# Reordering the score matmuls for the row maxima on the tensor engine, with a plain three-bank PSUM rotation

A Trainium2 kernel in raw Bass, reviewed for correctness before it was run.

## The reference

~~~python
import numpy as np
import jax
import jax.numpy as jnp
def _softmax(x, axis=-1):
    return jax.nn.softmax(x, axis=axis)
def _gelu(x):
    return jax.nn.gelu(x, approximate=True)
def _silu(x):
    return jax.nn.silu(x)
def _sigmoid(x):
    return jax.nn.sigmoid(x)
def _layernorm(x, axis=-1, eps=1e-05):
    m = jnp.mean(x, axis=axis, keepdims=True)
    v = jnp.var(x, axis=axis, keepdims=True)
    return (x - m) / jnp.sqrt(v + eps)
def _scatter_add(tgt, idx, src, axis=0):
    return tgt.at[idx].add(src)
def _segment_sum(src, seg, n):
    return jax.ops.segment_sum(src, seg, n)
kernel_name = 'mk_xattn_ffn_d1_seqx_r8_f3c8b1'
def setup_inputs(seed: int=0):
    np.random.seed(seed)
    _w = jnp.asarray
    def _rec_inputs():
        import jax
        import jax.numpy as jnp
        _rk = jax.random.key(seed)
        x = -0.0002928 + 1 * jax.random.normal(jax.random.fold_in(_rk, 1), (64, 64, 256), jnp.float32)
        _lenS = 64 - jax.random.randint(jax.random.fold_in(_rk, 7), (64,), 0, max(1, 64 // 4) + 1, jnp.int32)
        _lenS2 = 64 - jax.random.randint(jax.random.fold_in(_rk, 8), (64,), 0, max(1, 64 // 4) + 1, jnp.int32)
        _ctx_2048P = jax.random.normal(jax.random.fold_in(_rk, 11), (64, 16, 256), jnp.float32)
        _ctx_2048c = jax.random.dirichlet(jax.random.fold_in(_rk, 511), 0.3 * jnp.ones((16,), jnp.float32), (64, 64))
        _ctx_2048t = jnp.einsum('bsk,bkd->bsd', _ctx_2048c, _ctx_2048P)
        _ctx_2048t = _ctx_2048t * jax.lax.rsqrt(jnp.mean(jnp.square(_ctx_2048t)) + 1e-12) * 0.953939
        ctx_2048 = -1.39393e-06 + 0.999914 * (_ctx_2048t + 0.3 * jax.random.normal(jax.random.fold_in(_rk, 611), (64, 64, 256), jnp.float32))
        return (x, ctx_2048)
    x, ctx_2048 = _rec_inputs()
    def _L0_xattn_setup():
        import math
        import jax, jax.numpy as jnp
        import numpy as np
        N_HEADS = 8
        CHANNELS = 64
        K_CH = CHANNELS // N_HEADS
        THETA = 10000.0
        def _rope_freqs(length, dim):
            inv_freq = 1.0 / THETA ** (jnp.arange(0, dim, 2, dtype=jnp.float32) / dim)
            f = jnp.arange(length, dtype=jnp.float32)[:, None] * inv_freq[None, :]
            return jnp.concatenate([f, f], axis=-1)
        def _apply_rotary(pos, t):
            half = t.shape[-1] // 2
            rot = jnp.concatenate([-t[..., half:], t[..., :half]], axis=-1)
            return t * jnp.cos(pos) + rot * jnp.sin(pos)
        def _proj(inp, W, b):
            return jnp.einsum('oc,bct->bot', W, inp) + b[None, :, None]
        key = jax.random.key(seed)
        ks = jax.random.split(key, 10)
        B, C, T = (4, CHANNELS, 256)
        bound = math.sqrt(6.0 / (C + C))
        def w(k):
            return jax.random.uniform(k, (C, C), jnp.float32, -bound, bound)
        return {'x': jax.random.normal(ks[0], (B, C, T), jnp.float32), 'c': jax.random.normal(ks[1], (B, C, T), jnp.float32), 'Wq': w(ks[2]), 'bq': jnp.zeros((C,), jnp.float32), 'Wk': w(ks[3]), 'bk': jnp.zeros((C,), jnp.float32), 'Wv': w(ks[4]), 'bv': jnp.zeros((C,), jnp.float32), 'Wo': w(ks[5]), 'bo': jnp.zeros((C,), jnp.float32)}
    _L0_xattn_all = _L0_xattn_setup()
    _L0_xattn_in = {k: v for k, v in _L0_xattn_all.items() if k in ('Wq', 'bq', 'Wk', 'bk', 'Wv', 'bv', 'Wo', 'bo')}
    del _L0_xattn_all
    def _L0_ffn_setup():
        import jax, jax.numpy as jnp
        import numpy as np
        TOPK = 2
        NORM_TOPK = True
        SCALE = 1.0
        EPS = 1e-09
        key = jax.random.key(seed)
        ks = jax.random.split(key, 9)
        h, i, E = (256, 128, 16)
        std = 0.02
        return {'x': jax.random.normal(ks[0], (1, 256, h), jnp.float32), 'Wr': jax.random.normal(ks[1], (E, h), jnp.float32) * std, 'bias': jnp.zeros((E,), jnp.float32), 'Wg': jax.random.normal(ks[2], (E, h, i), jnp.float32) * std, 'Wu': jax.random.normal(ks[3], (E, h, i), jnp.float32) * std, 'Wd': jax.random.normal(ks[4], (E, i, h), jnp.float32) * std, 'sWg': jax.random.normal(ks[5], (h, i), jnp.float32) * std, 'sWu': jax.random.normal(ks[6], (h, i), jnp.float32) * std, 'sWd': jax.random.normal(ks[7], (i, h), jnp.float32) * std}
    _L0_ffn_all = _L0_ffn_setup()
    _L0_ffn_in = {k: v for k, v in _L0_ffn_all.items() if k in ('Wr', 'bias', 'Wg', 'Wu', 'Wd', 'sWg', 'sWu', 'sWd')}
    del _L0_ffn_all
    return {'x': x, 'ctx_2048': ctx_2048, 'L0_xattn_Wq': _L0_xattn_in['Wq'], 'L0_xattn_bq': _L0_xattn_in['bq'], 'L0_xattn_Wk': _L0_xattn_in['Wk'], 'L0_xattn_bk': _L0_xattn_in['bk'], 'L0_xattn_Wv': _L0_xattn_in['Wv'], 'L0_xattn_bv': _L0_xattn_in['bv'], 'L0_xattn_Wo': _L0_xattn_in['Wo'], 'L0_xattn_bo': _L0_xattn_in['bo'], 'L0_ffn_Wr': _L0_ffn_in['Wr'], 'L0_ffn_bias': _L0_ffn_in['bias'], 'L0_ffn_Wg': _L0_ffn_in['Wg'], 'L0_ffn_Wu': _L0_ffn_in['Wu'], 'L0_ffn_Wd': _L0_ffn_in['Wd'], 'L0_ffn_sWg': _L0_ffn_in['sWg'], 'L0_ffn_sWu': _L0_ffn_in['sWu'], 'L0_ffn_sWd': _L0_ffn_in['sWd']}
def reference(x, ctx_2048, L0_xattn_Wq, L0_xattn_bq, L0_xattn_Wk, L0_xattn_bk, L0_xattn_Wv, L0_xattn_bv, L0_xattn_Wo, L0_xattn_bo, L0_ffn_Wr, L0_ffn_bias, L0_ffn_Wg, L0_ffn_Wu, L0_ffn_Wd, L0_ffn_sWg, L0_ffn_sWu, L0_ffn_sWd):
    import jax
    import jax.numpy as jnp
    def _L0_xattn_ref(x, c, Wq, bq, Wk, bk, Wv, bv, Wo, bo):
        import math
        import jax, jax.numpy as jnp
        import numpy as np
        N_HEADS = 8
        CHANNELS = 64
        K_CH = CHANNELS // N_HEADS
        THETA = 10000.0
        def _rope_freqs(length, dim):
            inv_freq = 1.0 / THETA ** (jnp.arange(0, dim, 2, dtype=jnp.float32) / dim)
            f = jnp.arange(length, dtype=jnp.float32)[:, None] * inv_freq[None, :]
            return jnp.concatenate([f, f], axis=-1)
        def _apply_rotary(pos, t):
            half = t.shape[-1] // 2
            rot = jnp.concatenate([-t[..., half:], t[..., :half]], axis=-1)
            return t * jnp.cos(pos) + rot * jnp.sin(pos)
        def _proj(inp, W, b):
            return jnp.einsum('oc,bct->bot', W, inp) + b[None, :, None]
        b, _, t_t = x.shape
        t_s = c.shape[2]
        q_emb = _rope_freqs(t_t, K_CH)
        k_emb = _rope_freqs(t_s, K_CH)
        def split_heads(t):
            return t.reshape(b, N_HEADS, K_CH, t.shape[2]).transpose(0, 1, 3, 2)
        q = split_heads(_proj(x, Wq, bq))
        k = split_heads(_proj(c, Wk, bk))
        v = split_heads(_proj(c, Wv, bv))
        q = _apply_rotary(q_emb, q)
        k = _apply_rotary(k_emb, k)
        scores = jnp.einsum('bhtc,bhsc->bhts', q, k) / math.sqrt(K_CH)
        p_attn = jax.nn.softmax(scores, axis=-1)
        out = jnp.einsum('bhts,bhsc->bhtc', p_attn, v)
        out = out.transpose(0, 1, 3, 2).reshape(b, N_HEADS * K_CH, t_t)
        return _proj(out, Wo, bo)
    def _L0_ffn_ref(x, Wr, bias, Wg, Wu, Wd, sWg, sWu, sWd):
        import jax, jax.numpy as jnp
        import numpy as np
        TOPK = 2
        NORM_TOPK = True
        SCALE = 1.0
        EPS = 1e-09
        b, s, h = x.shape
        E = Wr.shape[0]
        xt = x.reshape(b * s, h)
        logits = xt @ Wr.T + bias
        probs = jax.nn.softmax(logits, axis=-1)
        topk_val, topk_idx = jax.lax.top_k(probs, TOPK)
        if NORM_TOPK:
            w = topk_val / (jnp.sum(topk_val, axis=-1, keepdims=True) + EPS)
        else:
            w = topk_val
        w = w * SCALE
        g = jnp.einsum('th,ehi->tei', xt, Wg)
        u = jnp.einsum('th,ehi->tei', xt, Wu)
        y = jnp.einsum('tei,eih->teh', jax.nn.silu(g) * u, Wd)
        oh = jax.nn.one_hot(topk_idx, E, dtype=x.dtype)
        routed = jnp.einsum('tke,tk,teh->th', oh, w, y)
        shared = jax.nn.silu(xt @ sWg) * (xt @ sWu) @ sWd
        return (routed + shared).reshape(b, s, h)
    x = x + _L0_xattn_ref(_layernorm(x, axis=-1), ctx_2048, L0_xattn_Wq, L0_xattn_bq, L0_xattn_Wk, L0_xattn_bk, L0_xattn_Wv, L0_xattn_bv, L0_xattn_Wo, L0_xattn_bo)
    x = x + _L0_ffn_ref(_layernorm(x, axis=-1), L0_ffn_Wr, L0_ffn_bias, L0_ffn_Wg, L0_ffn_Wu, L0_ffn_Wd, L0_ffn_sWg, L0_ffn_sWu, L0_ffn_sWd)
    return x
_drawn_inputs = setup_inputs
def setup_inputs(seed=0):
    import zlib
    import numpy as np
    out = dict(_drawn_inputs(seed))
    spreads = {'L0_xattn_bq': (0.0, 0.1),
     'L0_xattn_bk': (0.0, 0.676),
     'L0_xattn_bv': (0.0, 0.389),
     'L0_xattn_bo': (0.0, 0.333),
     'L0_ffn_bias': (0.0, 0.8)}
    factors = {'L0_ffn_Wr': 7.57,
     'L0_ffn_Wg': 7.009,
     'L0_ffn_Wu': 6.93,
     'L0_ffn_Wd': 6.93,
     'L0_ffn_sWg': 5.048,
     'L0_ffn_sWu': 4.928,
     'L0_ffn_sWd': 4.959}
    for name, (base, spread) in spreads.items():
        noise = np.random.default_rng([zlib.crc32(name.encode()), seed]).standard_normal(out[name].shape)
        drawn = base * np.exp(spread * noise) if base else spread * noise
        out[name] = jnp.asarray(drawn.astype(out[name].dtype))
    for name, factor in factors.items():
        out[name] = (out[name] * factor).astype(out[name].dtype)
    return out
~~~

## The kernel before

This version passed the check below.

Parts that the change does not touch are left out, as marked.

~~~python
import itertools
from contextlib import ExitStack
import concourse.bass as bass
from concourse import mybir
ALU = mybir.AluOpType
ACT = mybir.ActivationFunctionType
AX = mybir.AxisListType
F32 = mybir.dt.float32
BF16 = mybir.dt.bfloat16
I32 = mybir.dt.int32
class Step:
    def __init__(self, r, i=None, turn=4):
        self.r, self.i, self.turn = r, i, turn
    def batch(self, off=0):
        return self.r + off if self.i is None else self.turn * self.i + (self.r + off)
    def pair(self, off=0):
        h = (self.r + off) // 2
        return h if self.i is None else self.turn // 2 * self.i + h
    def mod(self, n, off=0):
        return (self.r + off) % n
    def odd_pair(self, off=0):
        return (self.r + off) // 2 % 2
    def value(self, per_batch, add):
        v = per_batch * self.r + add
        return v if self.i is None else (self.turn * per_batch) * self.i + v
    def pairs(self, off, per=1, add=0):
        v = per * ((self.r + off) // 2) + add
        return v if self.i is None else (self.turn // 2 * per) * self.i + v
    def turns(self, off, n, per, add=0):
        v = per * ((self.r + off) // n) + add
        return v if self.i is None else (self.turn // n * per) * self.i + v
    def has(self, off, n=64):
        return self.i is not None or 0 <= self.r + off < n
def wait(eng, sem, value, most=None):
    if isinstance(value, int):
        if most is not None:
            value = min(value, most)
        if value <= 0:
            return
    eng.wait_ge(sem, value)
def xattn_moe(nc, x, ctx_in, w6, bias6, rope, ident_in, w_router, b_router, w_gu, w_down,
              shared_gu, shared_down, counts, below, out):
    NB, C, T = 64, 64, 256
    P = 128
    H, D = 8, 8
    ORDER = (0, 2, 4, 6, 1, 3, 5, 7)
    NP = NB // 2
    PARTS = 3
    KR = PARTS * PARTS * D
    MROW = 96
    SCALE = float(D) ** -0.5
    EPS = 1e-5
    E, I = 16, 128
    TT = NP
    NS = 79
    SLOT_NUMBERS = 80
    ROW = T + 4
    BIG = 1024.0
    REGION = 4224
    BLANK = E * REGION
    RING = 12
    GROUP = 4
    SIZES = (4,) * 7 + (2, 2)
    GROUPS = len(SIZES)
    W = GROUP * E
    NC = GROUPS * E
# ... lines 67 to 72 left out
    EARLY = 28
    SPOTS = ((64, 3), (64, 5), (64, 7), (65, 3), (65, 6), (66, 3), (67, 4), (68, 1), (68, 4), (68, 6), (69, 1), (69, 4),
# ... lines 75 to 77 left out
    LATE_COPY = 28
    PLACED = [(8 * g + 17, 6) for g in range(6)] + [(62, 6), (66, 4), (69, 2)]
    slots = nc.dram_tensor("slots", (BLANK + P, ROW), F32, kind="Internal").ap()
    results = nc.dram_tensor("results", (2 * TT * P, T), F32, kind="Internal").ap()
    SLOTS = PARTS + 2 * PARTS - 1
    WIDE = 62
    scratch = nc.dram_tensor("parts", (NP, SLOTS, P, T), BF16, kind="Internal").ap()
    with ExitStack() as stack:
        def sb(name, shape, dt=F32):
            return stack.enter_context(nc.sbuf_tensor(name, shape, dt))
        def psum(name):
            return stack.enter_context(nc.psum_tensor(name, [P, 512], F32))
        def sem(name):
            return stack.enter_context(nc.semaphore(name))
        X = sb("X", [P, NP, T])
# ... lines 93 to 115 left out
        QK = sb("QK", [P, 8, H, T], BF16)
        Q = [QK[:, i] for i in range(4)]
        K = [QK[:, 4 + i] for i in range(4)]
        M = sb("M", [P, 2, 2 * H])
# ... lines 120 to 122 left out
        V = [wide[:, 1024 * i:1024 * i + 1024].rearrange("p (s b h e) -> p s b h e", s=2, b=2, h=H) for i in range(2)]
        Pr = [sb(f"Pr{i}", [P, 2 * T]) for i in range(H)]
        Vcols = [wide[:, 1024 * i:1024 * i + 1024] for i in range(2)]
        O = sb("O", [P, T])
        rden = sb("rden", [P, 16])
        On = [sb(f"On{i}", [P, 2, P]) for i in range(2)]
        OT = sb("OT", [P, T])
# ... lines 130 to 146 left out
        LG = sb("LG", [P, TT * E])
        route_sb = sb("route_sb", [P, 6, W])
        CU = sb("CU", [P, GROUPS + 1, W])
# ... lines 150 to 152 left out
        slot = sb("slot", [P, 2, TT], I32)
        small = sb("small", [P, 3, E])
        base, fill_at, ones = small[:, 0], small[:, 1].bitcast(I32), small[:, 2, 0:1]
        total, n_new, le, use = [sb(name, [P, NC]) for name in ("total", "n_new", "le", "use")]
        n_i = sb("n_i", [P, NC], I32)
        n_f, end, at_row = [sb(name, [P, NC + E]) for name in ("n_f", "end", "at_row")]
        slope, taken_by = sb("slope", [P, 2, NC]), sb("taken_by", [P, 2, NC])
        tab_f = sb("tab_f", [P, 4])
        tile_no = sb("tile_no", [P, 2])
        stored = sb("stored", [1, 1])[:]
        table = sb("table", [1, 2, P], I32)
        owner, first_row = table[:, 0], table[:, 1]
        prob = On[0][:, 0, :].rearrange("p (k n) -> p k n", n=TT)
        gate = On[1][:, 1, 0:2 * TT].rearrange("p (k n) -> p k n", n=TT)
        Lm, Le = Pr[4], Pr[5]
        ids_out = sb("ids_out", [P, 8], mybir.dt.int32)
        xg = wide[:].rearrange("p (a t) -> p a t", a=8)
        sg = work[:, 0:2].rearrange("p a b t -> p a (b t)")
        aT = [work[:, 2 + i].rearrange("p b t -> p (b t)") for i in range(2)]
        ar = [OT[:, P * i:P * i + P] for i in range(2)]
        ys = [Pr[n // 2][:, T * (n % 2):T * (n % 2) + T] for n in range(8)]
        pair_in = xT_all[:, 0:24].rearrange("p (m k n) c t -> p m k n (c t)", m=3, k=2, n=4)
        bank_s = [psum(f"bank_s{i}") for i in range(3)]
        bank_st = [psum(f"bank_st{i}") for i in range(2)]
        bank_o = psum("bank_o")
        bank_a = psum("bank_a")
        bank_b = psum("bank_b")
        def bank_of_scores(r, k):
            return (bank_st + bank_s)[(H * (r - WIDE) + k) % 5] if r >= WIDE else bank_st[k % 2]
        tile_bank = (bank_a, bank_b)
        up_bank, mid_bank, down_bank = bank_st, (bank_o, bank_s[2]), bank_s[0:2]
        taken = [((n - 11) % 16 % 3, 1)[(n - 11) % 16 == 15] for n in range(2 * H)]
        S_BANK = (taken[:H], taken[H:])
        S_BACK = [[next(d for d in range(1, 9) if taken[H * m + k - d] == taken[H * m + k]) for k in range(H)]
                  for m in range(2)]
        s_x = [sem(f"s_xin{g}") for g in range(8)]
        s_w = sem("s_w")
        s_zero = sem("s_zero")
        s_pad = sem("s_pad")
        s_padc = sem("s_padc")
        s_wd = sem("s_wd")
        s_ck = [sem(f"s_ck{i}") for i in range(2)]
        s_cv = [sem(f"s_cv{i}") for i in range(2)]
        s_ptw = [sem(f"s_ptw{i}") for i in range(4)]
        s_stk = [sem(f"s_stk{i}") for i in range(4)]
        s_mr = [sem(f"s_mr{i}") for i in range(2)]
        s_st1 = sem("s_st1")
        s_mv1 = sem("s_mv1")
        s_std1 = sem("s_std1")
        s_ln1 = sem("s_ln1")
        s_x0 = sem("s_x0")
        s_x1 = sem("s_x1")
        s_ident = sem("s_ident")
        s_ident_b = sem("s_ident_b")
        s_rstd1 = sem("s_rstd1")
        s_rc1 = sem("s_rc1")
        s_xn = sem("s_xn")
        s_proj = sem("s_proj")
        s_vp = sem("s_vp")
        s_rope = sem("s_rope")
        s_dim = sem("s_dim")
        s_bias = sem("s_bias")
        s_wqk = sem("s_wqk")
        s_turn = sem("s_turn")
        s_rs = sem("s_rs")
        s_qk = sem("s_qk")
# ... lines 219 to 222 left out
        s_S = sem("s_S")
        s_red = sem("s_red")
        s_hi = sem("s_hi")
        s_msp = sem("s_msp")
# ... lines 227 to 292 left out
        FIRST, LAST = -8, 73
        DRAIN = 64
        LOOP = None
# ... lines 296 to 308 left out
        SWAP_APART = 1
        LN1 = (0, 1, 2, 4, 8, 14, 20, 26, 32)
        BY_ROOT = 3
        SCALED = {1: 3, 5: 4, 7: 5, 9: 6, 11: 7}
        BATCHES, NORMED = {-3: (0, 1), -2: ()}, {-6: (0, 1), -4: ()}
        PAD = 64
        MINUS = -1.0058441162109375
        Qf, Kf = [q.bitcast(F32) for q in Q], [k.bitcast(F32) for k in K]
        STORES = {}
# ... lines 318 to 346 left out
        def read_parts(eng, dst, batch, qk_):
            g = scratch[batch // 2]
            rows = [[2 * H * T, PARTS * D], [P * T * qk_, PARTS], [1, H * T]]
            eng.dma_start(dst[0:KR].rearrange("r h t -> r (h t)"),
                          bass.AP(tensor=g.tensor, offset=g.offset + PARTS * P * T * qk_ + batch % 2 * H * T,
                                  ap=rows)).then_inc(s_stk[batch % 4], 16)
        block = stack.enter_context(nc.Block())
        @block.sync
        def _(sp):
# ... lines 356 to 364 left out
            sp.dma_start(tab[:].rearrange("p a t -> p (a t)"),
                         bass.AP(tensor=rope.tensor, offset=rope.offset,
                                 ap=[[H * 2 * T, D], [0, 2 * H], [1, 2 * T]])).then_inc(s_w, 16)
            def alone(sem_, value):
# ... lines 369 to 402 left out
            def step(at):
# ... lines 404 to 410 left out
                if at.r in (17, 21, 25, 29):
                    weights((at.r - 17) // 4)
                if at.i is None and at.r == 60:
                    late_weights()
                if at.i is None and at.r == DRAIN:
                    expert_weights()
                if at.r % 2 == 0 and at.has(8):
# ... lines 418 to 420 left out
                if at.r % 2 == 0 and at.has(4):
                    pair = known(at.pair(4))
                    alone(s_vp, at.pairs(4, add=-1))
                    load(ctx_v, s_cv, at, 4, pair)
                if at.i is None and at.r == -3:
                    sp.wait_ge(s_pad, 3)
                    sp.wait_ge(s_padc, 3)
                    sp.wait_ge(s_zero, 10)
                for batch in BATCHES.get(at.r, (at.r + 3,) if at.has(3) else ()):
                    c, pair = batch % 4, batch // 2
                    alone(s_ptw[2 * (pair % 2)], 16 * (pair // 2 + 1))
# ... lines 432 to 457 left out
            def feed(at):
                if at.has(0, NS):
                    read = known(at.value(1, -7))
                    row = early[at.r] if at.i is None and at.r < 8 else nc.values_load(first_row[0:1, bass.ds(at.batch(), 1)], engines=[mybir.EngineType.SP],
                                         min_val=0, max_val=BLANK,
                                         skip_runtime_bounds_check_because="at most the blank tile's row by its minimum")
# ... lines 464 to 509 left out
        def _(pool):
# ... lines 511 to 563 left out
            def split_maxima(at):
                c = at.mod(2)
                wait(pool, s_red, at.value(8, 24))
                wait(pool, s_TM, at.value(1, 1))
                nc.gpsimd.tensor_tensor(Mb[:, c, 0, :], M[:, c, :], newton[:, 2:3].to_broadcast([P, 2 * H]),
# ... lines 569 to 572 left out
            def step(at):
# ... lines 574 to 584 left out
                if at.r in SCALED:
                    scales(SCALED[at.r])
                for what, g, k, first, end in STORES.get(at.r, ()):
                    if what == "number":
                        number(g, k)
# ... lines 590 to 631 left out
        def _(act):
# ... lines 633 to 657 left out
            def step(at):
# ... lines 659 to 666 left out
                for k in range(H):
# ... lines 668 to 672 left out
                    if at.has(0):
# ... lines 674 to 676 left out
                        nc.scalar.activation(Pr[k][:], bank_of_scores(at.r, k)[:], ACT.Exp, scale=SCALE).then_inc(s_exp, 1)
                    for pair in NORMED.get(at.r, (at.pair(6),) if at.r % 2 == 0 and at.has(6) else ()) if k == 1 else ():
                        p = pair % 2
                        if pair == 1:
# ... lines 681 to 733 left out
            def tile(at, n, base):
# ... lines 735 to 739 left out
                if at.has(-3, n):
                    if at.i is None and at.r == 3:
                        act.wait_ge(s_sd, EARLY)
                    implied(act, at, s_d, at.value(1, base - 4))
# ... lines 744 to 746 left out
                if at.has(-1, n):
                    if at.i is None and at.r == 1:
                        act.wait_ge(s_sa, EARLY)
                    implied(act, at, s_a, at.value(1, base - 2))
# ... lines 751 to 758 left out
        def _(dve):
# ... lines 760 to 871 left out
            DUE = {(60, 5): (6, range(0, 2)), (60, 7): (6, range(2, 4)), (61, 1): (6, range(4, 6)),
# ... lines 873 to 878 left out
            SPREAD = {(0, 6): (0,), (0, 7): (1,), (1, 0): (2,), (1, 1): (3,), (1, 6): (4,), (1, 7): (5,),
# ... lines 880 to 924 left out
                                                        ALU.mult, ALU.add)
                if n == 8:
                    op = nc.vector.tensor_tensor(slope[:, 1], at_row[:, 1:NC + 1], at_row[:, 0:NC], ALU.subtract)
                if n == 9:
                    op = nc.vector.tensor_tensor(taken_by[:], slope[:],
                                                 le[:].rearrange("p (o c) -> p o c", o=1).to_broadcast([P, 2, NC]), ALU.mult)
                if n == 10:
                    op = nc.vector.tensor_reduce(tab_f[:, 0:2], taken_by[:], AX.X, ALU.add)
                if n == 11:
                    op = nc.vector.scalar_tensor_tensor(tab_f[:, 1:2], tile_no[:, 1:2], float(P), tab_f[:, 1:2],
                                                        ALU.mult, ALU.add)
                if n == 12:
                    op = nc.vector.tensor_scalar(tab_f[:, 1:2], tab_f[:, 1:2], float(BLANK), None, ALU.min)
                op.then_inc(s_tab, 1)
            TABLES = {(69, 5): (0, 1, 2, 3), (69, 7): (4, 5, 6), (70, 1): (7, 8, 9), (70, 3): (10, 11, 12)}
            def variance(pair):
                wait(dve, s_mv2, pair + 1)
                nc.vector.tensor_scalar(vv[:, pair % 2, 0:1], mv2[:, pair % 2, 1:2], EPS, None, ALU.add).then_inc(s_guess, 1)
            STATS = {((p - 10) // 2, 4 * (p % 2) + 3): p for p in range(4, NP)}
            def step(at):
                for k in range(H):
                    if at.r % 2 == 1 and at.has(-3) and k == 3:
                        wait(dve, s_x2, at.pairs(-3, add=1))
                    if at.r % 2 == 1 and at.has(-3) and k == 4:
                        wait(dve, s_st2, at.pairs(-3, add=1))
                    if at.has(2):
                        c = at.mod(2)
                        wait(dve, s_S, at.value(8, 16 + k + 1))
                        if k == 0:
                            wait(dve, s_msp, at.value(1, 1))
                        nc.vector.tensor_reduce(M[:, c, 2 * ORDER[k]:2 * ORDER[k] + 2],
                                                bank_s[S_BANK[c][k]][:].rearrange("p (a s) -> p a s", a=2),
                                                AX.X, ALU.max).then_inc(s_red, 1)
                    if k == 2 and at.r % 2 == 1 and at.has(-3):
                        pair = at.pair(-3)
                        xp = X[:, bass.ds(pair, 1), :].rearrange("p a t -> p (a t)")
                        wait(dve, s_WO, at.pairs(-3, add=1))
                        nc.vector.scalar_tensor_tensor(xp, bank_b[:, 0:T], beff[:, 0:1], xp,
                                                       ALU.add, ALU.add).then_inc(s_x2, 1)
                    if k == 3 and at.r % 2 == 1 and at.has(-3):
                        nc.vector.bn_stats(st2[:], X[:, bass.ds(at.pair(-3), 1), :]
                                           .rearrange("p a t -> p (a t)")).then_inc(s_st2, 1)
                    if k == 4 and at.r % 2 == 1 and at.has(-3):
                        nc.vector.bn_aggr(mv2[:, at.odd_pair(-3), :], st2[:]).then_inc(s_mv2, 1)
                    if k == 0 and at.r % 2 == 0 and at.has(-4) and at.pair(-4) < NP - 1:
                        variance(at.pair(-4))
                    if (at.r, k) == (65, 5):
                        variance(NP - 1)
                    if k == (3 if at.r == DRAIN else 2) and at.r % 2 == 0 and at.has(-6):
                        if at.i is None and at.r == 6:
                            dve.wait_ge(s_wr, 64)
                            constants()
                        wait(dve, s_lg, at.pairs(-6, add=1))
                        apart(dve)
                        nc.vector.tensor_tensor(LG[:, bass.ds(E * at.pair(-6), E)], bank_b[:, 0:E],
                                                br[:], ALU.add).then_inc(s_lge, 1)
                    if k == 5 and at.has(-1):
                        o = bank_a[:, 0:T].rearrange("p (a j e) -> p a j e", a=2, e=32)[:, :, :, 0:2 * D + 2]
                        o = o.rearrange("p a j (g e) -> p a j g e", g=2)
                        wait(dve, s_T1, at.value(1, 0))
                        wait(dve, s_On, at.value(1, -1))
                        nc.vector.reciprocal(rden[:].rearrange("p (a j g) -> p a j g", a=2, g=2),
                                             o[:, :, :, :, D]).then_inc(s_rc, 1)
# ... lines 988 to 1015 left out
                    for n in ops:
                        route(g, n)
                    for t in TABLES.get((at.r, k), ()):
                        tables(t)
                    if (at.r, k) == (70, 6):
# ... lines 1021 to 1100 left out
            for g in range(7, GROUPS):
                for j in range(2 * SIZES[g]):
                    combine(g, j)
        @block.tensor
        def _(pe):
            pe.wait_ge(s_wd, 32)
            def held(at, bank, main):
                for sem_, value, most in ((main,) if at.i is not None else (main, *readers(at, bank))):
                    wait(pe, sem_, value, most)
            def readers(at, bank):
                even = at.r % 2 == 0
                if bank is bank_a:
                    return ((s_tme, at.value(1, 1), NB), (s_On, at.value(1, -1), NB),
                            (s_Ve, at.pairs(0 if even else 1, add=1), NP))
# ... lines 1115 to 1117 left out
                        (s_xte, at.pairs(norm if even else -7, add=1), NP), (s_lge, at.pairs(norm, add=1), NP))
            def shared_matmuls(n, first, end):
                if first <= n < end:
                    wait(pe, s_sa, n - 1)
                    wait(pe, s_xte, n + 1)
                    for u in range(2):
                        for c in range(2):
                            last = nc.tensor.matmul(up_bank[n % 2][:, I * u:I * u + I], sgu[:, c, I * u:I * u + I],
                                                    xT_all[:, n, c, :], start=(c == 0), stop=(c == 1))
                    last.then_inc(s_sg, 1)
                if first <= n - 2 < end:
                    j = n - 2
                    wait(pe, s_sa, j + 1)
                    wait(pe, s_sx, j - 1)
                    nc.tensor.matmul(down_bank[j % 2][:, 0:T], aT[j % 2][:, 0:P], sd[:],
                                     start=True, stop=True).then_inc(s_sd, 1)
            def values(at, group):
                off = -group
                wait(pe, s_exp, at.value(8, 8 * off + 4 * group + 4))
                if group == 0:
                    wait(pe, s_Ve, at.pairs(0, add=1))
                    wait(pe, s_Oe, at.value(1, 0))
                b = at.mod(2, off)
                for chunk in range(2):
                    for j in range(4):
                        first = 32 * (H * (2 * chunk + b) + 2 * j + group) - (D + 1) * group
                        last = nc.tensor.matmul(bank_o[32 * j:32 * j + 32, 0:T],
                                                Vcols[at.odd_pair(off)][:, first:first + 32],
                                                Pr[4 * group + j][:, T * chunk:T * chunk + T],
                                                start=(group == 0 and chunk == 0), stop=(group == 1 and chunk == 1))
                last.then_inc(s_PV, 1)
            def scores(at, k):
                c = at.mod(4, 2)
                if k == 0:
                    v = 32 * ((at.r + 2) // 4 + 1)
                    wait(pe, s_stk[c], v if at.i is None else 32 * at.i + v)
                wait(pe, s_red, at.value(8, 16 + k + 1 - S_BACK[at.mod(2)][k]))
                for t in range(2):
                    last = nc.tensor.matmul(bank_s[S_BANK[at.mod(2)][k]][:, T * t:T * t + T],
                                            Q[c][0:KR, ORDER[k], P * t:P * t + P], K[c][0:KR, ORDER[k], :],
                                            start=True, stop=True)
                last.then_inc(s_S, 1)
            def step(at):
                even = at.r % 2 == 0
                if at.r == -3:
                    pe.wait_ge(s_rope, 1)
                    nc.tensor.matmul(bank_o[:, 0:1], w[:, 5, :], bias[:, 5:6], start=True, stop=True).then_inc(s_bo, 1)
                if at.r == -2:
                    pe.wait_ge(s_rope, 2)
                if at.r == -1:
                    pe.wait_ge(s_ident_b, 1)
                if at.r == 0:
                    pe.wait_ge(s_beff, 1)
                for k in range(H):
                    if at.has(2):
                        for head in {3: (), 6: (6, 7), 7: ()}.get(k, (k,)):
                            scores(at, head)
                    if k == 4 and at.has(6):
                        p = at.odd_pair(6)
                        if even:
                            wait(pe, s_xn, at.pairs(6, add=1))
                            held(at, bank_b, (s_lge, at.pairs(-6, add=1), NP))
                        else:
                            wait(pe, s_ck[p], at.turns(5, 4, 16, 16))
                            if at.r > -5:
                                held(at, bank_b, (s_x2, at.pairs(-3, add=1), NP))
                        bank = bank_a if at.r == -5 else bank_b
                        source = xn if even else ctx_k
                        if at.r < -4:
                            pe.wait_ge(s_wqk, at.r + 7)
                        nc.tensor.matmul(bank[:, 0:T], w_qk[:, 0 if even else 1, :], source[:, p, :],
                                         start=True, stop=True).then_inc(s_proj, 1)
                        if at.r == -6:
                            pe.wait_ge(s_dim, 32)
                            pe.wait_ge(s_w, 32)
                            nc.tensor.matmul(bank_o[:, 2:6], by_dim[:], bias[:, 0:4],
                                             start=True, stop=True).then_inc(s_bias, 1)
                    if at.has(0):
                        c = at.mod(4)
                        if k == 0:
                            m = at.mod(2)
                            v = 16 * (at.r // 2 + 1)
                            wait(pe, s_mr[m], v if at.i is None else 32 * at.i + v)
                        wait(pe, s_exp, at.value(8, k - 4 if (at.r, k) >= (WIDE, 5) else k - 1 if (at.r, k) < (WIDE, 2) else 0))
                        if (at.r, k) == (WIDE, 2):
                            pe.wait_ge(s_red, H * NB)
                        for s in range(2):
                            last = nc.tensor.matmul(bank_of_scores(at.r, k)[:, T * s:T * s + T],
                                                    K[c][0:MROW + 2, ORDER[k], P * s:P * s + P],
                                                    Q[c][0:MROW + 2, ORDER[k], :], start=True, stop=True)
                        last.then_inc(s_ST, 1)
                    if k == 2 and at.has(2):
                        scores(at, 3)
                    if not even and k == 1 and at.has(-3):
                        held(at, bank_b, (s_BTe, at.pairs(-3, add=1), NP))
                        nc.tensor.matmul(bank_b[:, 0:T], w[:, 5, :], OT[:], start=True, stop=True).then_inc(s_WO, 1)
                    if even and k == (3 if at.r == DRAIN else 2) and at.has(-6):
                        if at.i is None and at.r == 6:
                            pe.wait_ge(s_wr, 64)
                        held(at, bank_b, (s_xte, at.pairs(-6, add=1), NP))
                        for c in range(2):
                            last = nc.tensor.matmul(bank_b[:, 0:E], xT_all[:, at.pair(-6), c, :], wr[:, c, :],
                                                    start=(c == 0), stop=(c == 1))
                        last.then_inc(s_lg, 1)
                    if k == 2 and at.has(1):
                        wait(pe, s_msp, at.value(1, 2))
                        if (at.r - 1, 6) in PLACED:
                            wait(pe, s_rt, placed(PLACED.index((at.r - 1, 6)), 1) - 1)
                        held(at, bank_a, (s_On, at.value(1, -1), NB) if even else (s_Ve, at.pairs(1, add=1), NP))
                        nc.tensor.transpose(bank_a[:].bitcast(BF16)[0:4 * H, 0:P],
                                            Mb[:, at.mod(2, 1)].rearrange("p a h -> p (a h)"),
                                            ident_b[:]).then_inc(s_TM, 1)
                    if k == 2 and at.has(-1):
                        values(at, 1)
                    if k == 4 and at.has(-1):
                        wait(pe, s_Oe, at.value(1, 0))
                        held(at, bank_a, (s_tme, at.value(1, 2), NB))
                        if (at.r - 1, 6) in PLACED and not at.has(1):
                            wait(pe, s_rt, placed(PLACED.index((at.r - 1, 6)), 1) - 1)
                        for t in range(2):
                            last = nc.tensor.transpose(bank_a[:, P * t:P * t + P], O[:, P * t:P * t + P], ident[:])
                        last.then_inc(s_T1, 1)
                    if k == 6 and at.has(0):
                        values(at, 0)
                    if even and k == 6 and at.has(-2):
                        wait(pe, s_On, at.value(1, 0))
                        held(at, bank_b, (s_rope, at.value(1, 7), NB))
                        if at.i is None:
                            wait(pe, s_lge, at.pairs(-6, add=1))
                        for t in range(2):
                            last = nc.tensor.transpose(bank_b[:, P * t:P * t + P], On[at.odd_pair(-2)][:, t, :], ident[:])
                        last.then_inc(s_BT, 1)
                    if even and k == 7 and at.has(2):
                        p = at.odd_pair(2)
                        wait(pe, s_cv[p], at.turns(2, 4, 16, 16))
                        held(at, bank_a, (s_On, at.value(1, 0), NB))
                        if at.i is None:
                            wait(pe, s_tme, at.value(1, 2))
                        for s in range(2):
                            last = nc.tensor.matmul(bank_a[:, P * s:P * s + P], ctx_v[:, p, P * s:P * s + P],
                                                    w[:, 4, :], start=True, stop=True)
                        last.then_inc(s_vp, 1)
                    if not even and k == 7 and at.has(-5):
                        wait(pe, s_xs, at.pairs(-5, add=1))
                        held(at, bank_b, (s_rope, at.value(1, 7), NB))
                        if at.i is None:
                            wait(pe, s_x2, at.pairs(-3, add=1), NP)
                        for c in range(2):
                            last = nc.tensor.transpose(bank_b[:, P * c:P * c + P],
                                                       ring[:, at.pair(-5) % RING, P * c:P * c + P], ident[:])
                        last.then_inc(s_xt, 1)
                    g = PLACED.index((at.r, k)) if (at.r, k) in PLACED else -1
                    if g >= 0:
                        cols = E * SIZES[g]
                        wait(pe, s_rt, ranked(g, 12 + SIZES[g]))
                        held(at, bank_a, (s_On, at.value(1, 0), NB))
                        nc.tensor.matmul(bank_a[:, 0:cols], low[:, 0, :], MM[:, 0:cols], start=True, stop=False)
                        nc.tensor.matmul(bank_a[:, 0:cols], low[:, 1, :], CU[:, g, 0:cols], start=False,
                                         stop=True).then_inc(s_pos, 1)
                        if g == GROUPS - 1:
                            nc.tensor.matmul(bank_a[:, 256 - NC:256], low[:, 1, :], CU[:, 1:GROUPS + 1, 0:E],
                                             start=True, stop=True).then_inc(s_carry, 1)
                    if (at.r, k) == (70, 5):
                        pe.wait_ge(s_tab, 13)
                        for c in range(2):
                            last = nc.tensor.matmul(bank_a[0:1, P * (2 + c):P * (3 + c)], tab_f[:, c:c + 1], ident[:],
                                                    start=True, stop=True)
                        last.then_inc(s_tabt, 1)
                    n = shared_tile(at, k)
                    if n == 0:
                        pe.wait_ge(s_late, 32)
                        pe.wait_ge(s_exp, H * NB)
                        pe.wait_ge(s_red, H * NB)
                    shared_matmuls(n, 0, EARLY)
            pe.wait_ge(s_zero, 7)
            steps(pe, step)
            pe.wait_ge(s_owner, 1)
            def tile(at, n, base, load, gate_up, down):
                if at.has(0, n):
# ... lines 1297 to 1299 left out
                    for c in range(2):
                        last = nc.tensor.transpose(tile_bank[at.mod(2)][:, P * c:P * c + P],
                                                   rows_[:, P * c:P * c + P], ident[:])
                    last.then_inc(s_t, 1)
                if at.has(-1, n):
                    m = at.mod(2, -1)
                    implied(pe, at, s_te, at.value(1, base))
                    if at.i is None and at.r == 1:
                        pe.wait_ge(s_sa, EARLY)
                        pe.wait_ge(s_gu, 16 * 8)
                    weights = gate_up(at)
                    for c in range(2):
                        last = nc.tensor.matmul(up_bank[m][:, 0:2 * I], xTs[m][:, c, :], weights(c),
                                                start=(c == 0), stop=(c == 1))
                    last.then_inc(s_g, 1)
                if at.has(-2, n):
                    m = at.mod(2, -2)
                    implied(pe, at, s_he, at.value(1, base - 3))
                    wait(pe, s_a, at.value(1, base - 1))
                    nc.tensor.transpose(mid_bank[m][:, 0:P], ar[m][:], ident[:]).then_inc(s_h, 1)
                if at.has(-4, n):
                    m = at.mod(2, -4)
                    if at.i is None and at.r == 4:
                        pe.wait_ge(s_sx, EARLY)
                        pe.wait_ge(s_wx, 16 * 4)
                    implied(pe, at, s_ye, at.value(1, base - 5))
                    implied(pe, at, s_he, at.value(1, base - 3))
                    weights = down(at)
                    nc.tensor.matmul(down_bank[m][:, 0:T], aT[m][:, 0:P], weights,
                                     start=True, stop=True).then_inc(s_d, 1)
            expert = {}
# ... lines 1331 to 1333 left out
            def slot_gate_up(at):
                e = expert_of(at, -1)
                if at.i is None:
                    apart(pe)
                return lambda c: wgu[:, bass.ds(e, 1), c, :].rearrange("p a i -> p (a i)")
            def slot_down(at):
                key = (at.i is None, at.r - 4)
                e = expert[key] if key in expert else expert_of(at, -4)
                if at.i is None:
                    apart(pe)
                return wd[:, bass.ds(e, 1), :].rearrange("p a t -> p (a t)")
            def expert_of(at, off):
                e = nc.values_load(owner[0:1, bass.ds(at.batch(off), 1)], engines=[mybir.EngineType.PE],
                                   min_val=0, max_val=E - 1,
                                   skip_runtime_bounds_check_because="a count of experts, at most E - 1 by its minimum")
                expert[(at.i is None, at.r + off)] = e
                return e
            steps(pe, lambda at: tile(at, NS, 0, slot_rows, slot_gate_up, slot_down), 0, None, NS + 4)
# ... lines 1352 to 1356 left out
def kernel(**inputs):
# ... lines 1358 to 1360 left out
    H, D, T = 8, 8, 256
# ... lines 1362 to 1372 left out
    ang = np.arange(T, dtype=np.float32)[None, :] * np.tile(freq, 2)[:, None]
    sign = np.where(np.arange(D) < D // 2, -1.0, 1.0).astype(np.float32)[:, None]
    one = np.stack([np.cos(ang), np.sin(ang) * sign], axis=1).astype(np.float32)
    rope = np.tile(np.repeat(one, H, axis=0), (2, 1, 1))
    arrays = {"x_dram": x, "ctx_dram": ctx, "w6": np.ascontiguousarray(w6),
              "bias6": np.ascontiguousarray(np.tile(b6, (2, 1))), "rope": np.ascontiguousarray(rope),
              "ident_dram": np.eye(128, dtype=np.float32)}
    m = {n: np.asarray(inputs["L0_ffn_" + n]) for n in ("Wr", "bias", "Wg", "Wu", "Wd", "sWg", "sWu", "sWd")}
    E, P = 16, 128
# ... lines 1382 to 1384 left out
    arrays |= {
        "w_router": np.ascontiguousarray(m["Wr"].T), "b_router": np.tile(m["bias"][None], (P, 1)),
        "w_gu": np.concatenate([m["Wg"], m["Wu"]], axis=2), "w_down": np.ascontiguousarray(m["Wd"]),
        "s_gu": np.concatenate([m["sWg"], m["sWu"]], axis=1), "s_down": np.ascontiguousarray(m["sWd"]),
        "counts": np.tile(counts, (P, 1)), "below": below,
    }
    nc = bacc.Bacc("TRN2", target_bir_lowering=False, num_devices=1)
    args = [nc.dram_tensor(n, a.shape, mybir.dt.from_np(a.dtype), kind="ExternalInput").ap() for n, a in arrays.items()]
    out = nc.dram_tensor("out", (4096, T), F32, kind="ExternalOutput").ap()
# ... lines 1394 to 1397 left out
~~~

## The change

The change replaces the 16-entry table of score banks (`taken`, `S_BANK`, `S_BACK`) with a rotation over the three `bank_s` banks. Score number n goes to bank n % 3, and its matmul waits for the reduction three places back. The scores of a batch are spread differently over a tensor-engine step: heads 3, 4 and 5 sit around the transpose and `values(at, 1)` at k = 2. Head 0 of the next batch is issued at k = 6 of the current step, so the vector engine already has a maximum to reduce when the next step begins.

~~~diff
--- before.py
+++ after.py
@@ -180,12 +180,10 @@
         def bank_of_scores(r, k):
             return (bank_st + bank_s)[(H * (r - WIDE) + k) % 5] if r >= WIDE else bank_st[k % 2]
         tile_bank = (bank_a, bank_b)
         up_bank, mid_bank, down_bank = bank_st, (bank_o, bank_s[2]), bank_s[0:2]
-        taken = [((n - 11) % 16 % 3, 1)[(n - 11) % 16 == 15] for n in range(2 * H)]
-        S_BANK = (taken[:H], taken[H:])
-        S_BACK = [[next(d for d in range(1, 9) if taken[H * m + k - d] == taken[H * m + k]) for k in range(H)]
-                  for m in range(2)]
+        def scores_bank(r, k):
+            return bank_s[(H * (r + 2) + k) % 3]
         s_x = [sem(f"s_xin{g}") for g in range(8)]
         s_w = sem("s_w")
         s_zero = sem("s_zero")
         s_pad = sem("s_pad")
@@ -952,9 +950,9 @@
                         wait(dve, s_S, at.value(8, 16 + k + 1))
                         if k == 0:
                             wait(dve, s_msp, at.value(1, 1))
                         nc.vector.tensor_reduce(M[:, c, 2 * ORDER[k]:2 * ORDER[k] + 2],
-                                                bank_s[S_BANK[c][k]][:].rearrange("p (a s) -> p a s", a=2),
+                                                scores_bank(at.r, k)[:].rearrange("p (a s) -> p a s", a=2),
                                                 AX.X, ALU.max).then_inc(s_red, 1)
                     if k == 2 and at.r % 2 == 1 and at.has(-3):
                         pair = at.pair(-3)
                         xp = X[:, bass.ds(pair, 1), :].rearrange("p a t -> p (a t)")
@@ -1145,16 +1143,15 @@
                                                 Vcols[at.odd_pair(off)][:, first:first + 32],
                                                 Pr[4 * group + j][:, T * chunk:T * chunk + T],
                                                 start=(group == 0 and chunk == 0), stop=(group == 1 and chunk == 1))
                 last.then_inc(s_PV, 1)
-            def scores(at, k):
-                c = at.mod(4, 2)
+            def scores(r, k):
+                c = (r + 2) % 4
                 if k == 0:
-                    v = 32 * ((at.r + 2) // 4 + 1)
-                    wait(pe, s_stk[c], v if at.i is None else 32 * at.i + v)
-                wait(pe, s_red, at.value(8, 16 + k + 1 - S_BACK[at.mod(2)][k]))
+                    pe.wait_ge(s_stk[c], 32 * ((r + 2) // 4 + 1))
+                wait(pe, s_red, H * (r + 2) + k + 1 - 3)
                 for t in range(2):
-                    last = nc.tensor.matmul(bank_s[S_BANK[at.mod(2)][k]][:, T * t:T * t + T],
+                    last = nc.tensor.matmul(scores_bank(r, k)[:, T * t:T * t + T],
                                             Q[c][0:KR, ORDER[k], P * t:P * t + P], K[c][0:KR, ORDER[k], :],
                                             start=True, stop=True)
                 last.then_inc(s_S, 1)
             def step(at):
@@ -1168,11 +1165,17 @@
                     pe.wait_ge(s_ident_b, 1)
                 if at.r == 0:
                     pe.wait_ge(s_beff, 1)
                 for k in range(H):
-                    if at.has(2):
-                        for head in {3: (), 6: (6, 7), 7: ()}.get(k, (k,)):
-                            scores(at, head)
+                    if at.r == -2 and k == 0:
+                        scores(at.r, 0)
+                    if at.has(2) and k in (0, 1, 5):
+                        scores(at.r, (1, 2, None, None, None, 6)[k])
+                    if k == 6:
+                        if at.has(2):
+                            scores(at.r, 7)
+                        if at.has(3):
+                            scores(at.r + 1, 0)
                     if k == 4 and at.has(6):
                         p = at.odd_pair(6)
                         if even:
                             wait(pe, s_xn, at.pairs(6, add=1))
@@ -1206,9 +1209,9 @@
                                                     K[c][0:MROW + 2, ORDER[k], P * s:P * s + P],
                                                     Q[c][0:MROW + 2, ORDER[k], :], start=True, stop=True)
                         last.then_inc(s_ST, 1)
                     if k == 2 and at.has(2):
-                        scores(at, 3)
+                        scores(at.r, 3)
                     if not even and k == 1 and at.has(-3):
                         held(at, bank_b, (s_BTe, at.pairs(-3, add=1), NP))
                         nc.tensor.matmul(bank_b[:, 0:T], w[:, 5, :], OT[:], start=True, stop=True).then_inc(s_WO, 1)
                     if even and k == (3 if at.r == DRAIN else 2) and at.has(-6):
@@ -1226,10 +1229,14 @@
                         held(at, bank_a, (s_On, at.value(1, -1), NB) if even else (s_Ve, at.pairs(1, add=1), NP))
                         nc.tensor.transpose(bank_a[:].bitcast(BF16)[0:4 * H, 0:P],
                                             Mb[:, at.mod(2, 1)].rearrange("p a h -> p (a h)"),
                                             ident_b[:]).then_inc(s_TM, 1)
+                    if k == 2 and at.has(2):
+                        scores(at.r, 4)
                     if k == 2 and at.has(-1):
                         values(at, 1)
+                    if k == 2 and at.has(2):
+                        scores(at.r, 5)
                     if k == 4 and at.has(-1):
                         wait(pe, s_Oe, at.value(1, 0))
                         held(at, bank_a, (s_tme, at.value(1, 2), NB))
                         if (at.r - 1, 6) in PLACED and not at.has(1):
~~~

## The check

The check is the build for the chip, then a run in the instruction-level simulator with its race detector on. The run must end, and the outputs must be finite and agree with the reference within bounds. The ways it can end:

A. it passes
B. a data race: two accesses to the same memory (SBUF, PSUM or DRAM) that nothing orders, a PSUM bank conflict among them
C. a semaphore race: a wait that different increments can meet, or an increment or clear that is not ordered with a wait and can change what the wait sees
D. deadlock or hang: instructions wait on each other for ever, whether the build finds the cycle, the simulator stops, or the run times out
E. NaN or inf turns up in an output or on the way
F. wrong values: finite, but they differ from the reference by more than the check allows
G. a read of memory that was never written or still holds another tile's data, or an access out of bounds
H. the build refuses the kernel: no space, an operand or instruction that the hardware rules do not allow, or a check of the builder such as low-precision accumulation
I. the chip stops the program with an error

## The review, before the run

**Bank rotation.** The writer is PE in `scores` and the reader is the DVE `tensor_reduce` in `step`. Both index with `bank_s[(H * (r + 2) + k) % 3]`. For score n, PE waits `s_red >= n - 2`, so reductions 0 to n-3 are done, and reduction n-3 is the last reader of that bank. The write-after-read side is closed.

**Order of heads.** In the steady state a step issues 1 (k=0), 2 (k=1), 3, 4, 5 (k=2), 6 (k=5), 7 (k=6), then head 0 of the next batch. This is monotone and matches the DVE order, so counting on `s_S` works only if each score is issued exactly once.

**Count of `s_S`, start of the pipeline.** This place deserves the least trust. Head 0 has two issuing sites: `if at.r == -2 and k == 0: scores(at.r, 0)`, and at k = 6 `if at.has(3): scores(at.r + 1, 0)`.
- `has` returns `0 <= self.r + off < n` when `i` is None. The steps run from `FIRST = -8`, and PE's own body has an `at.r == -3` branch, so r = -3 is visited.
- At r = -3, `has(3)` tests 0 <= 0 < 64, which is true. The second site is not nested under `has(2)`, so `scores(-2, 0)` runs there.
- At r = -2, k = 0, `scores(-2, 0)` runs again. Batch 0, head 0 is scored twice, and `s_S` ends at 513 instead of 512.

**What the extra increment does.** DVE reduction 0 waits `s_S >= 8*(-2)+16+0+1 = 1`. The first copy meets that. The `s_msp` wait there has value -1 and is dropped.

PE then reaches the second copy. Its `s_red` wait is 0+0+1-3 = -2, also dropped. `s_stk[0] >= 32` is already met, and `s_rope >= 2` should be too, since the stacked Q and K already exist. So PE writes `bank_s[0]` again while DVE may be reading it, and nothing orders the two. The Trainium skill's PSUM page calls a TensorE write beside a VectorE access of one bank and quadrant a collision that the hardware does not arbitrate.

Every later reduction is off by one as well. Reduction n needs n+1 increments, which are now reached after score n-1. The read of bank n % 3 is therefore no longer ordered after the write of score n. For n = 1, `s_S >= 2` is met by the duplicate, before score 1 is known to have written bank 1. A read of unwritten PSUM is possible there. However, reduction 0 occupies DVE first while scores 1 and 2 run without waits, so the bank-0 race comes earlier.

**End of the pipeline.** `has(3)` stops at r = 60, which issues head 0 of batch 63, and r = 61 issues heads 1 to 7. Reductions still total 512, so `pe.wait_ge(s_red, H * NB)` before the wide banks and the shared matmuls is met.

**Deadlock.** The early head 0 needs `s_red >= 8(r+2)+6`, that is reductions 0 to 5 of the current step. Reduction 5 opens DVE's k = 5, before its `s_T1` wait, and PE issues that transpose at k = 4. Scores 4 and 5 at k = 2 need reductions 1 and 2, which precede DVE's `s_lg` and `s_WO` waits. The early `s_stk` wait depends on projections of earlier steps. In the visible code no cycle appears, and the extra `s_S` count only loosens waits.

**Loop form.** `scores` now takes a plain integer r and drops the `at.i` form. With `LOOP = None` that looks safe.

**Operands and numerics.** Matmul shapes, dtypes and `start`/`stop` flags are unchanged. Rewriting head 0 gives the same values. `s_S` is incremented by PE alone, in order, so the semaphore itself has no competing increments.

Chances: A 4%, B 85%, C 2%, D 3%, E 1%, F 2%, G 2%, H 0.5%, I 0.5%.

Forecast: B.

## The result

The version failed with a data race.

~~~text
PsumBankConflict: PSUM bank conflict (core 0): DVE READ(bank_s0) and the earlier PE WRITE(bank_s0) both use PSUM bank 0, partitions 0-31, and nothing orders them: the earlier instruction is PE instruction #10 and engine DVE is only synchronized with PE instructions through #8. Two engines may not access one 2048-byte PSUM bank within the same 32-partition quadrant at the same time, reads included and whether or not their bytes overlap (here partitions 0-127 on PE and 0-127 on DVE): the bank is one single-ported RAM per partition and the hardware does not arbitrate. On trn2 the NEFF runs to completion and NRT reports TRAINIUM_NC_ERROR_TYPE_PSUM_COLLISION (NRT_EXEC_COMPLETED_WITH_ERR, code 1004), a colliding read can return corrupted data and a colliding Activation or DVE write is mostly dropped; measured for every pairing of a PE write, an Activation read or write and a DVE read or write in one block, clean across quadrants and across banks. Order the two with a semaphore wait, or put them on different banks. (neuron-cc's scheduler fences such pairs, in a pass concourse does not run; Tile serializes the accesses to each PSUM bank.)
Prior Instruction I-10372 :  PE Matmult out=[dt.float32@bank_s0_set+256:[[512, 128], [1, 256]]] in=[dt.bfloat16@QK_set+8192:[[16384, 72], [1, 256]], dt.bfloat16@QK_set+128:[[16384, 72], [1, 128]]] start_tensor_calc=True stop_tensor_calc=True tile_size=(128, 128) tile_position=(0, 0)  update:S[s_S]++1
Current Instruction I-7037 : DVE TensorReduce wait:S[s_S]>=1 out=[dt.float32@M_set:[[32, 128], [1, 2]]] in=[dt.float32@bank_s0_set:[[512, 128], [256, 2], [1, 256]]] op=AluOpType.max axis=AxisListType.X  update:S[s_red]++1
~~~

## The repair

A later version passed the same check. Against the failing version:

~~~diff
--- before.py
+++ after.py
@@ -1167,19 +1167,19 @@
                     pe.wait_ge(s_beff, 1)
                 for k in range(H):
                     if at.r == -2 and k == 0:
                         scores(at.r, 0)
                     if at.has(2) and k in (0, 1, 5):
                         scores(at.r, (1, 2, None, None, None, 6)[k])
                     if k == 6:
                         if at.has(2):
                             scores(at.r, 7)
-                        if at.has(3):
+                        if at.has(3) and at.r > -3:
                             scores(at.r + 1, 0)
                     if k == 4 and at.has(6):
                         p = at.odd_pair(6)
                         if even:
                             wait(pe, s_xn, at.pairs(6, add=1))
                             held(at, bank_b, (s_lge, at.pairs(-6, add=1), NP))
                         else:
                             wait(pe, s_ck[p], at.turns(5, 4, 16, 16))
                             if at.r > -5:
~~~

## Why

**The fault.** After the change, head 0 of batch 0 has two issuing sites in the tensor engine's `step`:
- `if at.r == -2 and k == 0: scores(at.r, 0)`
- at k = 6, `if at.has(3): scores(at.r + 1, 0)`

The second site is meant to run one step ahead. With `i` None, `has(3)` is `0 <= self.r + off < n`, which at r = -3 is 0 <= 0 < 64 and therefore true. `FIRST` is -8, so r = -3 is visited, and `scores(-2, 0)` runs there. It runs again at r = -2, k = 0. Batch 0, head 0 is scored twice into `bank_s[0]` and raises `s_S` twice.

**How the message arises.** The matmuls that PE issues, counted from 1, are:
- r = -6: the projection (#1) and the `by_dim` matmul (#2).
- r = -5 and r = -4: one projection each (#3, #4).
- r = -3: the `s_bo` matmul (#5), the projection (#6), then the two halves of the first `scores(-2, 0)` (#7, #8).
- r = -2, k = 0: the two halves of the second copy (#9, #10).

This agrees with the tool. The vector engine is synchronized with PE "through #8", and the unordered write is "PE instruction #10". That write goes to `bank_s0_set+256`, the second half of the bank, and it updates `s_S`.

The first reduction has at.r = -2 and k = 0. It waits for `at.value(8, 16 + k + 1)` = -16 + 16 + 0 + 1 = 1, printed as `wait:S[s_S]>=1`. Instruction #8 brings `s_S` to 1, so the reduction may start while #9 and #10 rewrite the same bank.

Nothing makes the second copy wait for that reduction. The `pe.wait_ge(s_rope, 2)` between the copies does not order the two, since the tool finds nothing that does. Its wait `H * (r + 2) + k + 1 - 3` is -2, and `wait` returns without emitting anything for a value of 0 or less. Its `s_stk[0] >= 32` wait is the one the first copy already passed.

**Later effects.** The extra increment also shifts every later pairing. Reduction n waits for n + 1 increments, and score n now raises the count to n + 2. By its `s_S` wait, each reduction from n = 1 on would therefore be ordered after score n - 1, which lies in another bank, and no longer after score n. Other waits may still order some of them: on even steps from r = 6 the vector engine's `s_lg` wait at k = 2 puts reduction 3 after score 3. The run stopped at the first conflict, so these later effects were not run.

**The repair.** One line does it: `if at.has(3) and at.r > -3:`. The lookahead no longer runs at r = -3. From r = -2 to r = 60 it issues head 0 of batches 1 to 63, and the r = -2 site alone issues head 0 of batch 0. Each of the 512 scores is then issued once, and score n is the increment that reaches n + 1, which is what reduction n waits for.

This is a cure and not a silencing, because the surplus writes and the surplus increment are both gone. It also leaves batch 0, head 0 at r = -2, k = 0, where the version before the change had it.

**What is not at fault.** The repaired version passes with the following left as they were:
- the rotation in `scores_bank`;
- the `s_red` distance of three;
- the plain-integer `scores(r, k)`;
- the placement of heads 3 to 7 and of the lookahead in later steps.

**Not settled.** The evidence does not show whether deleting the r = -2 site and keeping the r = -3 one would also pass. That would issue the head before `pe.wait_ge(s_rope, 2)` (not run). It also does not show what values the faulty version would have produced.

## On a chip

Yes, wherever the accesses overlap in time: the Trainium skill's page "PSUM — Partial Sum Buffer" says that a TensorE write and a VectorE read of one bank and quadrant are not arbitrated, that the run ends with status 1004, and that the colliding read mostly returns wrong data. By the code's counts, the extra `s_S` increment could also let some later reductions read a bank before its score is known to have landed. No chip run is shown.

## The review in hindsight

The review named the fault and the letter. The deciding step was to treat "each score is issued exactly once" as a claim to be counted, and then to evaluate `has(3)` at r = -3: "0 <= 0 < 64, which is true. The second site is not nested under `has(2)`, so `scores(-2, 0)` runs there."

It then put numbers into the waits that might have saved the second copy. The `s_red` wait came to -2 and was dropped, and `s_stk[0]` was already met. The first reduction's wait came to `s_S >= 1`, which the first copy satisfies. That last wait is the one printed in the tool's message.

It also weighed the competing outcome, a read of unwritten bank 1 by reduction 1, and argued that the bank-0 conflict comes earlier; the run agrees. Its reading of the rest of the change, that the rotation, the wait distance, the deadlock order and the end of the pipeline hold, is borne out by the repaired version passing. One statement is too wide: not every later read loses its ordering, since on even steps from r = 6 the `s_lg` wait still puts reduction 3 after score 3. The forecast does not rest on it.

## What to carry to other kernels

When a change moves an item one trip earlier and adds a special case to start the pipeline, evaluate both guards at the trip just before the first one and check that each item is issued exactly once. Do the same at the last trip. A duplicated producer is dangerous even when it writes the same values: it can rewrite a buffer whose reader has been released, and its extra semaphore increment lets later waits that count on that semaphore pass one item too early.
